# First version of a fused two-layer pre-norm GNN kernel in raw Bass: sorted-edge windows, one-hot aggregation on TensorE, ring-buffered gathers, hand-written semaphores

A Trainium2 kernel in raw Bass, reviewed for correctness before it was run.

## The reference

~~~python
import numpy as np
import jax
import jax.numpy as jnp
def _softmax(x, axis=-1):
    return jax.nn.softmax(x, axis=axis)
def _gelu(x):
    return jax.nn.gelu(x, approximate=True)
def _silu(x):
    return jax.nn.silu(x)
def _sigmoid(x):
    return jax.nn.sigmoid(x)
def _layernorm(x, axis=-1, eps=1e-05):
    m = jnp.mean(x, axis=axis, keepdims=True)
    v = jnp.var(x, axis=axis, keepdims=True)
    return (x - m) / jnp.sqrt(v + eps)
def _scatter_add(tgt, idx, src, axis=0):
    return tgt.at[idx].add(src)
def _segment_sum(src, seg, n):
    return jax.ops.segment_sum(src, seg, n)
kernel_name = 'mk_gnn_preln_d2_gnn_r8_4cfd62'
def setup_inputs(seed: int=0):
    np.random.seed(seed)
    _w = jnp.asarray
    def _rec_inputs():
        import jax
        import jax.numpy as jnp
        _gk = jax.random.key(seed)
        x = -0.0003713 + 1 * jax.random.normal(jax.random.fold_in(_gk, 1), (6250, 128), jnp.float32)
        src = jax.random.randint(jax.random.fold_in(_gk, 2), (200000,), 0, 6250, jnp.int32)
        dst = jnp.minimum((6250 * jax.random.uniform(jax.random.fold_in(_gk, 3), (200000,)) ** 2.0).astype(jnp.int32), 49999)
        _o = jnp.argsort(dst, stable=True)
        src = src[_o]
        dst = dst[_o]
        edge_attr_64 = 0.000102155 + 1.00015 * jax.random.normal(jax.random.fold_in(_gk, 11), (200000, 64), jnp.float32)
        edge_weight = jax.random.uniform(jax.random.fold_in(_gk, 13), (200000,), jnp.float32, 0.0, 0.999999)
        return (x, src, dst, edge_attr_64, edge_weight)
    x, src, dst, edge_attr_64, edge_weight = _rec_inputs()
    def _L0_gnn_setup():
        import jax, jax.numpy as jnp
        import numpy as np
        N_NODES = 12500
        N_EDGES = 62500
        IN_CH = 128
        EDGE_CH = 64
        def _glorot(key, shape):
            fan_in, fan_out = (shape[0], shape[1])
            lim = (6.0 / (fan_in + fan_out)) ** 0.5
            return jax.random.uniform(key, shape, jnp.float32, -lim, lim)
        key = jax.random.key(seed)
        ks = jax.random.split(key, 14)
        x = jax.random.normal(ks[0], (N_NODES, IN_CH), jnp.float32)
        edge_index = jax.random.randint(ks[1], (2, N_EDGES), 0, N_NODES, jnp.int64)
        edge_attr = jax.random.normal(ks[2], (N_EDGES, EDGE_CH), jnp.float32)
        timestamps = jax.random.uniform(ks[3], (N_EDGES,), jnp.float32)
        We1 = _glorot(ks[4], (EDGE_CH, 2 * EDGE_CH))
        be1 = jnp.zeros((2 * EDGE_CH,), jnp.float32)
        We2 = _glorot(ks[5], (2 * EDGE_CH, IN_CH))
        be2 = jnp.zeros((IN_CH,), jnp.float32)
        Wt = _glorot(ks[6], (1, IN_CH))
        bt = jnp.zeros((IN_CH,), jnp.float32)
        Wn1 = _glorot(ks[7], (2 * IN_CH, IN_CH))
        bn1 = jnp.zeros((IN_CH,), jnp.float32)
        Wn2 = _glorot(ks[8], (IN_CH, IN_CH))
        bn2 = jnp.zeros((IN_CH,), jnp.float32)
        return {'x': x, 'edge_index': edge_index, 'edge_attr': edge_attr, 'timestamps': timestamps, 'We1': We1, 'be1': be1, 'We2': We2, 'be2': be2, 'Wt': Wt, 'bt': bt, 'Wn1': Wn1, 'bn1': bn1, 'Wn2': Wn2, 'bn2': bn2}
    _L0_gnn_all = _L0_gnn_setup()
    _L0_gnn_in = {k: v for k, v in _L0_gnn_all.items() if k in ('We1', 'be1', 'We2', 'be2', 'Wt', 'bt', 'Wn1', 'bn1', 'Wn2', 'bn2')}
    del _L0_gnn_all
    def _L1_gnn_setup():
        import jax, jax.numpy as jnp
        import numpy as np
        N_NODES = 6250
        key = jax.random.key(seed)
        ks = jax.random.split(key, 5)
        d_in, d_out = (128, 128)
        x = jax.random.normal(ks[0], (N_NODES, d_in), dtype=jnp.float32)
        edge_index = jax.random.randint(ks[1], (2, 100000), 0, N_NODES, dtype=jnp.int64)
        W1 = jax.random.normal(ks[2], (d_in, d_out), dtype=jnp.float32) * (1.0 / np.sqrt(d_in))
        b1 = jnp.zeros((d_out,), dtype=jnp.float32)
        W2 = jax.random.normal(ks[3], (d_out, d_out), dtype=jnp.float32) * (1.0 / np.sqrt(d_out))
        b2 = jnp.zeros((d_out,), dtype=jnp.float32)
        return {'x': x, 'edge_index': edge_index, 'W1': W1, 'b1': b1, 'W2': W2, 'b2': b2}
    _L1_gnn_all = _L1_gnn_setup()
    _L1_gnn_in = {k: v for k, v in _L1_gnn_all.items() if k in ('W1', 'b1', 'W2', 'b2')}
    del _L1_gnn_all
    return {'x': x, 'src': src, 'dst': dst, 'edge_attr_64': edge_attr_64, 'edge_weight': edge_weight, 'L0_gnn_We1': _L0_gnn_in['We1'], 'L0_gnn_be1': _L0_gnn_in['be1'], 'L0_gnn_We2': _L0_gnn_in['We2'], 'L0_gnn_be2': _L0_gnn_in['be2'], 'L0_gnn_Wt': _L0_gnn_in['Wt'], 'L0_gnn_bt': _L0_gnn_in['bt'], 'L0_gnn_Wn1': _L0_gnn_in['Wn1'], 'L0_gnn_bn1': _L0_gnn_in['bn1'], 'L0_gnn_Wn2': _L0_gnn_in['Wn2'], 'L0_gnn_bn2': _L0_gnn_in['bn2'], 'L1_gnn_W1': _L1_gnn_in['W1'], 'L1_gnn_b1': _L1_gnn_in['b1'], 'L1_gnn_W2': _L1_gnn_in['W2'], 'L1_gnn_b2': _L1_gnn_in['b2']}
def reference(x, src, dst, edge_attr_64, edge_weight, L0_gnn_We1, L0_gnn_be1, L0_gnn_We2, L0_gnn_be2, L0_gnn_Wt, L0_gnn_bt, L0_gnn_Wn1, L0_gnn_bn1, L0_gnn_Wn2, L0_gnn_bn2, L1_gnn_W1, L1_gnn_b1, L1_gnn_W2, L1_gnn_b2):
    import jax
    import jax.numpy as jnp
    def _L0_gnn_ref(x, edge_index, edge_attr, timestamps, We1, be1, We2, be2, Wt, bt, Wn1, bn1, Wn2, bn2):
        import jax, jax.numpy as jnp
        import numpy as np
        N_NODES = 12500
        N_EDGES = 62500
        IN_CH = 128
        EDGE_CH = 64
        def _glorot(key, shape):
            fan_in, fan_out = (shape[0], shape[1])
            lim = (6.0 / (fan_in + fan_out)) ** 0.5
            return jax.random.uniform(key, shape, jnp.float32, -lim, lim)
        ts = timestamps[:, None]
        ef = jax.nn.relu(edge_attr @ We1 + be1) @ We2 + be2
        tw = jax.nn.sigmoid(ts @ Wt + bt)
        ef = ef * tw
        row, col = (edge_index[0], edge_index[1])
        combined = jnp.concatenate([x[row], ef], axis=1)
        msg = jax.nn.relu(combined @ Wn1 + bn1) @ Wn2 + bn2
        out = jax.ops.segment_sum(msg, col, num_segments=x.shape[0])
        return out + x
    def _L1_gnn_ref(x, edge_index, W1, b1, W2, b2):
        import jax, jax.numpy as jnp
        import numpy as np
        N_NODES = 6250
        src, dst = (edge_index[0], edge_index[1])
        agg = jax.ops.segment_sum(x[src], dst, num_segments=x.shape[0])
        h = x + agg
        h = jax.nn.relu(h @ W1 + b1)
        h = h @ W2 + b2
        return jax.nn.relu(h)
    edge_index = jnp.stack([src, dst])
    h = jnp.maximum(_layernorm(x, axis=-1), 0.0)
    x = x + _L0_gnn_ref(h, edge_index, edge_attr_64, edge_weight, L0_gnn_We1, L0_gnn_be1, L0_gnn_We2, L0_gnn_be2, L0_gnn_Wt, L0_gnn_bt, L0_gnn_Wn1, L0_gnn_bn1, L0_gnn_Wn2, L0_gnn_bn2)
    h = jnp.maximum(_layernorm(x, axis=-1), 0.0)
    x = x + _L1_gnn_ref(h, edge_index, L1_gnn_W1, L1_gnn_b1, L1_gnn_W2, L1_gnn_b2)
    return x
_drawn_inputs = setup_inputs
def setup_inputs(seed=0):
    import zlib
    import numpy as np
    out = dict(_drawn_inputs(seed))
    spreads = {'L0_gnn_be1': (0.0, 0.1),
     'L0_gnn_be2': (0.0, 0.1),
     'L0_gnn_bt': (0.0, 0.65),
     'L0_gnn_bn1': (0.0, 0.1),
     'L0_gnn_bn2': (0.0, 0.1),
     'L1_gnn_b1': (0.0, 2.0),
     'L1_gnn_b2': (0.0, 2.0)}
    factors = {'edge_weight': 45.774, 'L0_gnn_Wt': 7.198}
    for name, (base, spread) in spreads.items():
        noise = np.random.default_rng([zlib.crc32(name.encode()), seed]).standard_normal(out[name].shape)
        drawn = base * np.exp(spread * noise) if base else spread * noise
        out[name] = jnp.asarray(drawn.astype(out[name].dtype))
    for name, factor in factors.items():
        out[name] = (out[name] * factor).astype(out[name].dtype)
    return out
~~~

## The kernel

A first version; none has passed the check yet.

The kernel runs both graph layers in one program, keeping node features and a transposed accumulator in SBUF. It multiplies node features by the upper half of Wn1 before gathering, and it applies Wn2 once per node after the segment sum. Edges are sorted by destination, so each block of 512 adds into a 64-column window through a one-hot matmul, with extra sweeps for wider blocks. A ring of four slots overlaps loads, gathers and the five engines, and every dependency is carried by a counted semaphore.

~~~python
from contextlib import ExitStack
import concourse.bass as bass
from concourse import mybir
F32 = mybir.dt.float32
F32R = mybir.dt.float32r
BF16 = mybir.dt.bfloat16
I32 = mybir.dt.int32
ALU = mybir.AluOpType
ACT = mybir.ActivationFunctionType
AX = mybir.AxisListType
P = 128
D = 128
K_EDGE = 64
N_NODES = 6250
N_EDGES = 200000
EPS = 1e-5
NT = -(-N_NODES // P)
GT = 7
NG = NT // GT
N_PAD = NT * P
assert NG * GT == NT
TB = 4
BLK = TB * P
RING = 4
NPAIR = -(-N_EDGES // (2 * BLK * RING)) * RING
NBODY = NPAIR // RING
NB = 2 * NPAIR
NTILE = NB * TB
E_PAD = NTILE * P
W_LOG2 = 6
W = 1 << W_LOG2
ACC = N_PAD + W
NBP = 98
NBJ = NB // NBP
assert NBP * NBJ == NB
MAX_SWEEPS = N_PAD // W + 1
FULL_TILES = N_EDGES // P
TAIL = N_EDGES % P
assert TAIL in (0, 32, 64, 96)
NP3 = 3
ZK = NP3 * NP3
def gnn_program(nc, x, ea, ew, src, dst_tiles, dst_blocks, We1, be1, We2, be2, Wt, bt, Wn1, bn1, Wn2, bn2,
                W1, b1, W2, b2, out):
    ctx = ExitStack()
    with ctx:
        def sb(name, shape, dt=F32):
            return ctx.enter_context(nc.sbuf_tensor(name, shape, dt))
        def sem(name):
            return ctx.enter_context(nc.semaphore(name))
        def dram(name, shape, dt=F32):
            return nc.dram_tensor(name, shape, dt, kind="Internal").ap()
        table0 = dram("table0", (N_PAD, D))
        table1 = dram("table1", (N_PAD, D))
        ew_rows = dram("ew_rows", (ZK, E_PAD), BF16)
        base_d = dram("base_d", (NB,), I32)
        span_d = dram("span_d", (NB,), I32)
        xs = sb("xs", [P, NT, D])
        nodes = sb("nodes", [P, NT, D])
        acc = sb("acc", [P, 2, ACC])
        stats = sb("stats", [P, NT, 6])
        mean = sb("mean", [P, NT])
        half = sb("half", [P, NT])
        var = sb("var", [P, NT])
        rstd = sb("rstd", [P, NT])
        shift = sb("shift", [P, NT])
        count_n = sb("count_n", [P, NT])
        stage = sb("stage", [P, GT, D])
        stage2 = sb("stage2", [P, GT, D])
        we1 = sb("we1", [P, D])
        we2 = sb("we2", [P, D])
        wn1a = sb("wn1a", [P, D])
        wn1b = sb("wn1b", [P, D])
        wn2 = sb("wn2", [P, D])
        w1 = sb("w1", [P, D])
        w2 = sb("w2", [P, D])
        cols = sb("cols", [P, 4])
        be1_c, be2_c, bt_c, b1_c = (cols[:, i:i + 1] for i in range(4))
        bn1_r = sb("bn1_r", [P, D])
        bn2_r = sb("bn2_r", [P, D])
        b2_r = sb("b2_r", [P, D])
        wt_f = sb("wt_f", [ZK, D])
        wt_p = sb("wt_p", [ZK, NP3, D], BF16)
        wt9 = sb("wt9", [ZK, D], BF16)
        ones = sb("ones", [P, P], F32R)
        iota_s = sb("iota_s", [P, W])
        ew_f = sb("ew_f", [P, E_PAD // P])
        ew_p = sb("ew_p", [P, NP3, E_PAD // P], BF16)
        dst_t = sb("dst_t", [P, NTILE], I32)
        dst_b = sb("dst_b", [NBP, NBJ, BLK], I32)
        least = sb("least", [NBP, NBJ], I32)
        span = sb("span", [NBP, NBJ], I32)
        base_first = sb("base_first", [1, NB], I32)
        base_now = sb("base_now", [1, NB], I32)
        base_all = sb("base_all", [P, NB], I32)
        span_row = sb("span_row", [1, NB], I32)
        sweeps_s = sb("sweeps_s", [1, 1], I32)
        rel = sb("rel", [P, NTILE])
        ea_s = sb("ea_s", [P, RING, BLK])
        ew_s = sb("ew_s", [ZK, RING, 2, BLK], BF16)
        idx = sb("idx", [P, RING, 2 * TB], I32)
        rows = sb("rows", [P, RING, 2, TB, D])
        hid = sb("hid", [P, 2, BLK])
        tw = sb("tw", [P, 2, BLK])
        ef = sb("ef", [P, 2, BLK])
        msg = sb("msg", [P, 2, TB, D])
        hot = sb("hot", [P, 2, TB, W], F32R)
        BANK = 512
        ps = ctx.enter_context(nc.psum_tensor("ps", [P, 8 * BANK], F32))
        p_hid = [ps[:, q * BANK:(q + 1) * BANK] for q in (0, 1)]
        p_z = ps[:, 2 * BANK:3 * BANK]
        p_ef = [ps[:, q * BANK:(q + 1) * BANK] for q in (3, 4)]
        p_pre = [ps[:, q * BANK:(q + 1) * BANK] for q in (5, 6)]
        p_agg = ps[:, 7 * BANK:7 * BANK + 4 * W].rearrange("p (q s w) -> p q s w", q=2, s=2)
        p_iota = ps[:, 7 * BANK + 4 * W:7 * BANK + 5 * W]
        p_turn = ps[:, 0:GT * D].rearrange("p (t d) -> p t d", t=GT)
        p_prod = ps[:, 2 * BANK:2 * BANK + GT * D].rearrange("p (t d) -> p t d", t=GT)
        ident = sb("ident", [P, P])
        x_loaded = [sem(f"x_loaded{g}") for g in range(NG)]
        params_loaded = sem("params_loaded")
        dst_loaded = sem("dst_loaded")
        ew_loaded = sem("ew_loaded")
        consts_made = sem("consts_made")
        base_made = sem("base_made")
        base_stored = sem("base_stored")
        base_loaded = sem("base_loaded")
        sweeps_made = sem("sweeps_made")
        ew_split = sem("ew_split")
        ew_stored = sem("ew_stored")
        wt_placed = sem("wt_placed")
        dve_chain = sem("dve_chain")
        var_made = sem("var_made")
        root_made = sem("root_made")
        stats_made = sem("stats_made")
        normed = sem("normed")
        turned = sem("turned")
        stage2_made = sem("stage2_made")
        prod_made = sem("prod_made")
        nodes_made = sem("nodes_made")
        xh_made = sem("xh_made")
        table0_stored = sem("table0_stored")
        table1_stored = sem("table1_stored")
        in_loaded = [sem(f"in_loaded{u}") for u in range(RING)]
        idx_loaded = [sem(f"idx_loaded{u}") for u in range(RING)]
        gathered = [[sem(f"gathered{u}{q}") for q in (0, 1)] for u in range(RING)]
        slot_free = sem("slot_free")
        z_done = sem("z_done")
        hid_mm = sem("hid_mm")
        ef_mm = sem("ef_mm")
        pre_mm = sem("pre_mm")
        agg_mm = sem("agg_mm")
        tw_made = sem("tw_made")
        hid_made = sem("hid_made")
        ef_made = sem("ef_made")
        pre_made = sem("pre_made")
        msg_made = sem("msg_made")
        acc_added = sem("acc_added")
        hot_made = sem("hot_made")
        rel_made = sem("rel_made")
        rel1_made = sem("rel1_made")
        x1_chain = sem("x1_chain")
        x1_stats = sem("x1_stats")
        out_chain = sem("out_chain")
        counts_moved = sem("counts_moved")
        acc_staged = sem("acc_staged")
        upd_mm = sem("upd_mm")
        x1_made = sem("x1_made")
        normed1 = sem("normed1")
        staged1 = sem("staged1")
        turned1 = sem("turned1")
        acc1_made = sem("acc1_made")
        idx1_loaded = [sem(f"idx1_loaded{u}") for u in range(RING)]
        gathered1 = [[sem(f"gathered1{u}{q}") for q in (0, 1)] for u in range(RING)]
        slot1_free = sem("slot1_free")
        hot1_made = sem("hot1_made")
        agg1_mm = sem("agg1_mm")
        acc1_added = sem("acc1_added")
        hid2_mm = sem("hid2_mm")
        hid2_made = sem("hid2_made")
        out_mm = sem("out_mm")
        out_made = sem("out_made")
        out_stored = sem("out_stored")
        N_PARAMS = 17
        block = ctx.enter_context(nc.Block())
        def group(ap, g):
            return ap[:, bass.ds(g * GT, GT)]
        def acc_group(g, which=0):
            v = acc[:, which, 0:N_PAD].rearrange("f (p t) -> f t p", t=NT)
            return v[:, bass.ds(g * GT, GT), :]
        @block.sync
        def _(sp):
            for g in range(NG):
                sp.dma_start(xs[:, g * GT:(g + 1) * GT, :],
                             x[:, g * GT * D:(g + 1) * GT * D].rearrange("p (t d) -> p t d", d=D))\
                  .then_inc(x_loaded[g], 16)
                if g == 0:
                    sp.dma_start(dst_b[:, :, :], dst_blocks).then_inc(dst_loaded, 16)
                    sp.dma_start(dst_t[:, :], dst_tiles).then_inc(dst_loaded, 16)
            for to, of in ((wn1a, Wn1[0:D, :]), (wn1b, Wn1[D:2 * D, :]), (we2, We2), (wn2, Wn2), (w1, W1), (w2, W2)):
                sp.dma_start(to[:, :], of).then_inc(params_loaded, 16)
            for q in (0, 1):
                sp.dma_start(we1[q * K_EDGE:(q + 1) * K_EDGE, :], We1).then_inc(params_loaded, 16)
            with nc.allow_non_contiguous_dma(reason="four bias columns"):
                for i, b in enumerate((be1, be2, bt, b1)):
                    sp.dma_start(cols[:, i:i + 1], b.rearrange("(p a) -> p a", a=1)).then_inc(params_loaded, 16)
            for to, b in ((bn1_r, bn1), (bn2_r, bn2), (b2_r, b2)):
                sp.dma_start(to[:, :], b.rearrange("(a d) -> a d", a=1).to_broadcast([P, D])).then_inc(params_loaded, 16)
            sp.dma_start(wt_f[:, :], Wt.to_broadcast([ZK, D])).then_inc(params_loaded, 16)
            sp.dma_start(ew_f[:, :], ew).then_inc(ew_loaded, 16)
            sp.wait_ge(base_made, 2)
            sp.dma_start(base_d.rearrange("(p j) -> p j", j=NBJ), least[:, :]).then_inc(base_stored, 16)
            sp.dma_start(span_d.rearrange("(p j) -> p j", j=NBJ), span[:, :]).then_inc(base_stored, 16)
            sp.wait_ge(base_stored, 32)
            one_row = base_d.rearrange("(a n) -> a n", a=1)
            sp.dma_start(base_first[:, :], one_row).then_inc(base_loaded, 16)
            sp.dma_start(span_row[:, :], span_d.rearrange("(a n) -> a n", a=1)).then_inc(base_loaded, 16)
            sp.dma_start(base_all[:, :], one_row.to_broadcast([P, NB])).then_inc(base_loaded, 16)
            sp.wait_ge(ew_split, 2)
            for k in range(NP3):
                for i in range(NP3):
                    sp.dma_start(ew_rows[NP3 * k + i, :].rearrange("(p c) -> p c", p=P), ew_p[:, i, :])\
                      .then_inc(ew_stored, 16)
                sp.dma_start(wt9[NP3 * k:NP3 * k + NP3, :], wt_p[NP3 * k:NP3 * k + NP3, k, :])\
                  .then_inc(wt_placed, 16)
            t0 = table0.rearrange("(p t) d -> p t d", t=NT)
            with sp.Fori(0, NG) as g:
                sp.wait_ge(nodes_made, g + 1)
                sp.dma_start(t0[:, bass.ds(g * GT, GT), :], nodes[:, bass.ds(g * GT, GT), :]).then_inc(table0_stored, 16)
            sp.wait_ge(ew_stored, 16 * ZK)
            sp.wait_ge(sweeps_made, 1)
            sweeps = sp.value_load(sweeps_s[0:1, 0:1], min_val=1, max_val=MAX_SWEEPS)
            ew_v = ew_rows.rearrange("k (n q c) -> k n q c", q=2, c=BLK)
            with sp.Fori(0, sweeps) as s:
                with sp.Fori(0, NBODY) as b:
                    for u in range(RING):
                        pair = b * RING + u
                        sp.wait_ge(slot_free, s * NPAIR + b * RING + u + 1)
                        sp.dma_start(idx[:, u, :], src[bass.ds(pair, 1), :, :].rearrange("a p t -> p (a t)"))\
                          .then_inc(idx_loaded[u], 16)
                        sp.dma_start(ea_s[:, u, :], ea[bass.ds(pair, 1), :, :].rearrange("a p c -> p (a c)"))\
                          .then_inc(in_loaded[u], 16)
                        sp.dma_start(ew_s[:, u, :, :], ew_v[:, bass.ds(pair, 1), :, :].rearrange("k a q c -> k (a q) c"))\
                          .then_inc(in_loaded[u], 16)
            sp.wait_ge(acc_added, sweeps * NB)
            sp.dma_start(count_n[:, :], acc[0:1, 1, 0:N_PAD].rearrange("a (p t) -> a p t", t=NT)).then_inc(counts_moved, 16)
            t1 = table1.rearrange("(p t) d -> p t d", t=NT)
            with sp.Fori(0, NG) as g:
                sp.wait_ge(normed1, g + 1)
                sp.dma_start(t1[:, bass.ds(g * GT, GT), :], nodes[:, bass.ds(g * GT, GT), :]).then_inc(table1_stored, 16)
            with sp.Fori(0, sweeps) as s:
                with sp.Fori(0, NBODY) as b:
                    for u in range(RING):
                        pair = b * RING + u
                        sp.wait_ge(slot1_free, s * NPAIR + b * RING + u + 1)
                        sp.dma_start(idx[:, u, :], src[bass.ds(pair, 1), :, :].rearrange("a p t -> p (a t)"))\
                          .then_inc(idx1_loaded[u], 16)
            ov = out.rearrange("p (t d) -> p t d", d=D)
            with sp.Fori(0, NG) as g:
                sp.wait_ge(out_made, g + 1)
                sp.dma_start(ov[:, bass.ds(g * GT, GT), :], xs[:, bass.ds(g * GT, GT), :]).then_inc(out_stored, 16)
            sp.wait_ge(out_stored, 16 * NG)
        @block.gpsimd
        def _(pool):
            pool.memset(ident[:, :], 0.0).then_inc(consts_made, 1)
            pool.memset(ones[:, :].bitcast(F32), 1.0).then_inc(consts_made, 1)
            pool.iota(iota_s[:, :], pattern=[[1, W]], base=0, channel_multiplier=0,
                      allow_small_or_imprecise_dtypes=True).then_inc(consts_made, 1)
            pool.wait_ge(consts_made, 3)
            pool.affine_select(out=ident[:, :], in_=ident[:, :], compare_op=ALU.not_equal, fill=1.0,
                               base=0, pattern=[[-1, P]], channel_multiplier=1).then_inc(consts_made, 1)
            pool.wait_ge(sweeps_made, 1)
            sweeps = pool.value_load(sweeps_s[0:1, 0:1], min_val=1, max_val=MAX_SWEEPS)
            def gathers(table, loaded, free, landed):
                with pool.Fori(0, sweeps * NBODY) as b:
                    for u in range(RING):
                        pool.wait_ge(free, b * RING + u + 1)
                        pool.wait_ge(loaded[u], b * 16 + 16)
                        for q in (0, 1):
                            for t in range(TB):
                                at = q * TB + t
                                pool.indirect_dma_start(
                                    rows[:, u, q, t, :], None, table,
                                    bass.IndirectOffsetOnAxis(ap=idx[:, u, at:at + 1], axis=0))\
                                    .then_inc(landed[u][q], 16)
            pool.wait_ge(table0_stored, 16 * NG)
            gathers(table0, idx_loaded, slot_free, gathered)
            pool.wait_ge(table1_stored, 16 * NG)
            gathers(table1, idx1_loaded, slot1_free, gathered1)
        @block.scalar
        def _(act):
            def root(which):
                act.wait_ge(var_made, which)
                act.activation(var[:, :], var[:, :], ACT.Sqrt).then_inc(root_made, 1)
            root(1)
            act.wait_ge(stats_made, 1)
            with act.Fori(0, NG) as g:
                for u in range(GT):
                    if u == 0:
                        act.wait_ge(turned, g + 1)
                        act.wait_ge(xh_made, g + 1)
                    t = g * GT + u
                    i = act.activation(stage[:, u, :], xs[:, bass.ds(t, 1), :].rearrange("p a d -> p (a d)"), ACT.Relu,
                                       bias=shift[:, bass.ds(t, 1)], scale=rstd[:, bass.ds(t, 1)])
                i.then_inc(normed, 1)
            act.wait_ge(sweeps_made, 1)
            sweeps = act.value_load(sweeps_s[0:1, 0:1], min_val=1, max_val=MAX_SWEEPS)
            def sigmoid(q, n):
                act.wait_ge(z_done, n)
                act.activation(tw[:, q, :], p_z, ACT.Sigmoid, bias=bt_c).then_inc(tw_made, 1)
            def hidden(q, n):
                act.wait_ge(hid_mm, n)
                act.activation(hid[:, q, :], p_hid[q], ACT.Relu, bias=be1_c).then_inc(hid_made, 1)
            def message(q, n):
                act.wait_ge(pre_made, n)
                m = msg[:, q, :, :].rearrange("p t d -> p (t d)")
                act.activation(m, m, ACT.Relu).then_inc(msg_made, 1)
            def pair_step(b, u, first):
                n = b * (2 * RING) + 2 * u
                if not first:
                    act.wait_ge(ef_made, n)
                sigmoid(0, n + 1)
                hidden(0, n + 1)
                if not first:
                    message(0, n - 1)
                hidden(1, n + 2)
                sigmoid(1, n + 2)
                if not first:
                    message(1, n)
            act.wait_ge(params_loaded, 16 * N_PARAMS)
            for u in range(RING):
                pair_step(0, u, u == 0)
            with act.Fori(1, sweeps * NBODY) as b:
                for u in range(RING):
                    pair_step(b, u, False)
            message(0, sweeps * NB)
            message(1, sweeps * NB)
            act.wait_ge(acc_added, sweeps * NB)
            with act.Fori(0, NG) as g:
                act.wait_ge(upd_mm, g + 1)
                act.activation(stage[:, :, :], acc_group(g), ACT.Copy).then_inc(acc_staged, 1)
            root(2)
            act.wait_ge(stats_made, 2)
            with act.Fori(0, NG) as g:
                for u in range(GT):
                    t = g * GT + u
                    i = act.activation(nodes[:, bass.ds(t, 1), :].rearrange("p a d -> p (a d)"),
                                       xs[:, bass.ds(t, 1), :].rearrange("p a d -> p (a d)"), ACT.Relu,
                                       bias=shift[:, bass.ds(t, 1)], scale=rstd[:, bass.ds(t, 1)])
                i.then_inc(normed1, 1)
            with act.Fori(0, NG) as g:
                act.wait_ge(hid2_mm, g + 1)
                act.wait_ge(out_mm, g + 1)
                act.activation(stage[:, :, :], p_turn, ACT.Relu, bias=b1_c).then_inc(hid2_made, 1)
        @block.tensor
        def _(pe):
            pe.wait_ge(consts_made, 4)
            pe.wait_ge(params_loaded, 16 * N_PARAMS)
            pe.sem_inc(turned, 1)
            with pe.Fori(0, NG) as g:
                pe.wait_ge(normed, g + 1)
                pe.wait_ge(stage2_made, g + 1)
                for u in range(GT):
                    i = pe.transpose(p_turn[:, u, :], stage[:, u, :], ident[:, :])
                i.then_inc(turned, 1)
                pe.wait_ge(stage2_made, g + 2)
                pe.wait_ge(nodes_made, g + 1)
                for u in range(GT):
                    i = pe.matmul(p_prod[:, u, :], stage2[:, u, :], wn1a[:, :], start=True, stop=True)
                i.then_inc(prod_made, 1)
            pe.wait_ge(sweeps_made, 1)
            sweeps = pe.value_load(sweeps_s[0:1, 0:1], min_val=1, max_val=MAX_SWEEPS)
            hot_f = hot[:, :, :, :].bitcast(F32)
            def weight_product(u, q):
                pe.matmul(p_z, wt9[:, :], ew_s[:, u, q, :], start=True, stop=True).then_inc(z_done, 1)
            def hidden_product(u, q):
                k = slice(q * K_EDGE, (q + 1) * K_EDGE)
                pe.matmul(p_hid[q], we1[k, :], ea_s[k, u, :], start=True, stop=True).then_inc(hid_mm, 1)
            def edge_product(q, n):
                pe.wait_ge(hid_made, n)
                pe.matmul(p_ef[q], we2[:, :], hid[:, q, :], start=True, stop=True).then_inc(ef_mm, 1)
            def message_product(q, n):
                pe.wait_ge(ef_made, n)
                for t in range(TB):
                    i = pe.matmul(p_pre[q][:, t * D:(t + 1) * D], ef[:, q, t * P:(t + 1) * P], wn1b[:, :],
                                  start=True, stop=True)
                i.then_inc(pre_mm, 1)
            def aggregate(n):
                pe.wait_ge(msg_made, n)
                pe.wait_ge(hot_made, n)
                for q in (0, 1):
                    for t in range(TB):
                        pe.matmul(p_agg[:, q, 0, :], msg[:, q, t, :], hot_f[:, q, t, :],
                                  start=(t == 0), stop=(t == TB - 1))
                    for t in range(TB):
                        i = pe.matmul(p_agg[:, q, 1, :], ones[:, :], hot[:, q, t, :],
                                      start=(t == 0), stop=(t == TB - 1))
                i.then_inc(agg_mm, 1)
            def pair_step(b, u, first):
                n = b * (2 * RING) + 2 * u
                pe.wait_ge(in_loaded[u], b * 32 + 32)
                weight_product(u, 0)
                hidden_product(u, 0)
                hidden_product(u, 1)
                edge_product(0, n + 1)
                pe.wait_ge(tw_made, n + 1)
                weight_product(u, 1)
                edge_product(1, n + 2)
                if not first:
                    aggregate(n)
                message_product(0, n + 1)
                message_product(1, n + 2)
            pe.wait_ge(wt_placed, 16 * NP3)
            pe.wait_ge(nodes_made, NG + 1)
            for u in range(RING):
                pair_step(0, u, u == 0)
            with pe.Fori(1, sweeps * NBODY) as b:
                for u in range(RING):
                    pair_step(b, u, False)
            aggregate(sweeps * NB)
            pe.sem_inc(upd_mm, 1)
            with pe.Fori(0, NG) as g:
                pe.wait_ge(acc_staged, g + 1)
                pe.wait_ge(x1_made, g + 1)
                for u in range(GT):
                    i = pe.matmul(p_prod[:, u, :], stage[:, u, :], wn2[:, :], start=True, stop=True)
                i.then_inc(upd_mm, 1)
            with pe.Fori(0, NG) as g:
                pe.wait_ge(staged1, g + 1)
                pe.wait_ge(acc1_made, g + 1)
                for u in range(GT):
                    i = pe.transpose(p_turn[:, u, :], stage2[:, u, :], ident[:, :])
                i.then_inc(turned1, 1)
            pe.sem_inc(slot1_free, RING)
            with pe.Fori(0, sweeps * NBODY) as b:
                for u in range(RING):
                    n = b * (2 * RING) + 2 * u
                    pe.wait_ge(hot1_made, n + 2)
                    for q in (0, 1):
                        pe.wait_ge(gathered1[u][q], b * (16 * TB) + 16 * TB)
                        for t in range(TB):
                            i = pe.matmul(p_agg[:, q, 0, :], rows[:, u, q, t, :], hot_f[:, q, t, :],
                                          start=(t == 0), stop=(t == TB - 1))
                    i.then_inc(agg1_mm, 1)
                    pe.sem_inc(slot1_free, 1)
            pe.wait_ge(acc1_added, sweeps * NB)
            pe.sem_inc(out_mm, 1)
            with pe.Fori(0, NG) as g:
                h = acc_group(g)
                pe.wait_ge(hid2_made, g + 1)
                pe.matmul(p_turn[:, 0:4, :], w1[:, :], h[:, 0:4, :], start=True, stop=True)
                pe.matmul(p_turn[:, 4:GT, :], w1[:, :], h[:, 4:GT, :], start=True, stop=True).then_inc(hid2_mm, 1)
                pe.wait_ge(hid2_made, g + 2)
                pe.wait_ge(out_made, g + 1)
                for u in range(GT):
                    i = pe.matmul(p_prod[:, u, :], stage[:, u, :], w2[:, :], start=True, stop=True)
                i.then_inc(out_mm, 1)
        @block.vector
        def _(dve):
            step = [0]
            def chain(instruction):
                step[0] += 1
                return instruction.then_inc(dve_chain, 1)
            def settle():
                dve.wait_ge(dve_chain, step[0])
            chain(dve.memset(acc[:, :, :], 0.0))
            chain(dve.memset(stats[:, :, :], 0.0))
            dve.wait_ge(dst_loaded, 32)
            chain(dve.tensor_reduce(least[:, :], dst_b[:, :, :], AX.X, ALU.min))
            chain(dve.tensor_reduce(span[:, :], dst_b[:, :, :], AX.X, ALU.max))
            settle()
            dve.tensor_tensor(span[:, :], span[:, :], least[:, :], ALU.subtract).then_inc(base_made, 2)
            dve.wait_ge(ew_loaded, 16)
            dve.wait_ge(params_loaded, 16 * N_PARAMS)
            for whole, parts in ((ew_f, ew_p), (wt_f, wt_p)):
                for i in range(NP3):
                    last = dve.tensor_copy(parts[:, i, :], whole[:, :])
                    if i < NP3 - 1:
                        chain(last)
                        settle()
                        chain(dve.tensor_tensor(whole[:, :], whole[:, :], parts[:, i, :], ALU.subtract))
                        settle()
                last.then_inc(ew_split, 1)
            def layer_norm_scales(which):
                m_even, s_even, m_odd, s_odd = (stats[:, :, i] for i in (1, 2, 4, 5))
                chain(dve.tensor_tensor(mean[:, :], m_even, m_odd, ALU.add))
                chain(dve.tensor_tensor(half[:, :], m_even, m_odd, ALU.subtract))
                chain(dve.tensor_tensor(var[:, :], s_even, s_odd, ALU.add))
                settle()
                chain(dve.tensor_scalar(mean[:, :], mean[:, :], 0.5, None, ALU.mult))
                chain(dve.tensor_scalar(half[:, :], half[:, :], 0.5, None, ALU.mult))
                settle()
                chain(dve.tensor_tensor(half[:, :], half[:, :], half[:, :], ALU.mult))
                settle()
                chain(dve.scalar_tensor_tensor(out=var[:, :], in0=var[:, :], scalar=1.0 / D, in1=half[:, :],
                                               op0=ALU.mult, op1=ALU.add))
                settle()
                dve.tensor_scalar(var[:, :], var[:, :], EPS, None, ALU.add).then_inc(var_made, 1)
                dve.wait_ge(root_made, which)
                chain(dve.reciprocal(rstd[:, :], var[:, :]))
                settle()
                dve.scalar_tensor_tensor(out=shift[:, :], in0=mean[:, :], scalar=-1.0, in1=rstd[:, :],
                                         op0=ALU.mult, op1=ALU.mult).then_inc(stats_made, 1)
            for g in range(NG):
                dve.wait_ge(x_loaded[g], 16)
                for t in range(g * GT, (g + 1) * GT):
                    i = dve.bn_stats(stats[:, t, :], xs[:, t, :])
            chain(i)
            settle()
            layer_norm_scales(1)
            dve.sem_inc(stage2_made, 1)
            dve.sem_inc(nodes_made, 1)
            dve.sem_inc(xh_made, 1)
            dve.wait_ge(params_loaded, 16 * N_PARAMS)
            bn1_g = bn1_r[:, :].rearrange("p (a d) -> p a d", a=1).to_broadcast([P, GT, D])
            with dve.Fori(0, NG) as g:
                dve.wait_ge(normed, g + 1)
                dve.tensor_tensor(group(xs, g), group(xs, g), stage[:, :, :], ALU.add).then_inc(xh_made, 1)
                dve.wait_ge(turned, g + 2)
                dve.tensor_copy(stage2[:, :, :], p_turn).then_inc(stage2_made, 1)
                dve.wait_ge(prod_made, g + 1)
                dve.tensor_tensor(group(nodes, g), p_prod, bn1_g, ALU.add).then_inc(nodes_made, 1)
            dve.wait_ge(base_loaded, 48)
            chain(dve.tensor_reduce(sweeps_s[:, :], span_row[:, :], AX.X, ALU.max))
            settle()
            chain(dve.tensor_scalar(sweeps_s[:, :], sweeps_s[:, :], W_LOG2, None, ALU.logical_shift_right))
            settle()
            dve.tensor_scalar(sweeps_s[:, :], sweeps_s[:, :], 1, None, ALU.add).then_inc(sweeps_made, 1)
            dve.wait_ge(sweeps_made, 1)
            sweeps = dve.value_load(sweeps_s[0:1, 0:1], min_val=1, max_val=MAX_SWEEPS)
            chain(dve.tensor_copy(p_iota, iota_s[:, :]))
            def first_windows():
                chain(dve.tensor_copy(base_now[:, :], base_first[:, :]))
                chain(dve.tensor_tensor(rel[:, :].rearrange("p (n t) -> p n t", t=TB),
                                        dst_t[:, :].rearrange("p (n t) -> p n t", t=TB),
                                        base_all[:, :].rearrange("p (n a) -> p n a", a=1).to_broadcast([P, NB, TB]),
                                        ALU.subtract))
                settle()
                chain(dve.memset(rel[:, FULL_TILES + (TAIL > 0):NTILE], -float(2 * N_PAD)))
                if TAIL:
                    chain(dve.memset(rel[TAIL:P, FULL_TILES:FULL_TILES + 1], -float(2 * N_PAD)))
                settle()
            def next_windows(done, n):
                dve.tensor_scalar(rel[:, :], rel[:, :], float(W), None, ALU.subtract).then_inc(done, 1)
                dve.tensor_scalar(base_now[:, :], base_now[:, :], W, N_PAD, ALU.add, ALU.min).then_inc(done, 1)
                dve.wait_ge(done, n * 2 + 2)
            iota_t = p_iota.rearrange("p (a w) -> p a w", a=1).to_broadcast([P, TB, W])
            def one_hot(b, u, q):
                at = b * (RING * 2 * TB) + (2 * u + q) * TB
                r = rel[:, bass.ds(at, TB)].rearrange("p (t a) -> p t a", a=1).to_broadcast([P, TB, W])
                return dve.tensor_tensor(hot[:, q, :, :], iota_t, r, ALU.is_equal)
            first_windows()
            dve.sem_inc(slot_free, RING)
            def window_base(blk):
                return dve.value_load(base_now[0:1, bass.ds(blk, 1)], min_val=0, max_val=N_PAD)
            def add_sums(total, blk, pairs):
                dve.wait_ge(agg_mm, pairs)
                for q in (0, 1):
                    at = window_base(blk + q)
                    to = acc[:, :, bass.ds(at, W)]
                    dve.wait_ge(acc_added, total + q)
                    dve.tensor_tensor(to, p_agg[:, q, :, :], to, ALU.add).then_inc(acc_added, 1)
            def pair_step(s, b, u, first):
                total = s * NB + b * (2 * RING) + 2 * u
                for q in (0, 1):
                    dve.wait_ge(ef_mm, total + q + 1)
                    dve.wait_ge(tw_made, total + q + 1)
                    dve.scalar_tensor_tensor(out=ef[:, q, :], in0=p_ef[q], scalar=be2_c, in1=tw[:, q, :],
                                             op0=ALU.add, op1=ALU.mult).then_inc(ef_made, 1)
                if not first:
                    add_sums(total - 2, b * (2 * RING) + 2 * u - 2, s * NPAIR + b * RING + u)
                for q in (0, 1):
                    one_hot(b, u, q).then_inc(hot_made, 1)
                for q in (0, 1):
                    dve.wait_ge(pre_mm, total + q + 1)
                    dve.wait_ge(gathered[u][q], (s * NBODY + b) * (16 * TB) + 16 * TB)
                    dve.tensor_tensor(msg[:, q, :, :].rearrange("p t d -> p (t d)"), p_pre[q],
                                      rows[:, u, q, :, :].rearrange("p t d -> p (t d)"), ALU.add)\
                       .then_inc(pre_made, 1)
                dve.wait_ge(pre_made, total + 2)
                dve.sem_inc(slot_free, 1)
            with dve.Fori(0, sweeps) as s:
                for u in range(RING):
                    pair_step(s, 0, u, u == 0)
                with dve.Fori(1, NBODY) as b:
                    for u in range(RING):
                        pair_step(s, b, u, False)
                add_sums(s * NB + NB - 2, NB - 2, s * NPAIR + NPAIR)
                dve.wait_ge(acc_added, s * NB + NB)
                next_windows(rel_made, s)
            dve.sem_inc(x1_made, 1)
            dve.wait_ge(counts_moved, 16)
            bn2_g = bn2_r[:, :].rearrange("p (a d) -> p a d", a=1).to_broadcast([P, GT, D])
            with dve.Fori(0, NG) as g:
                c = count_n[:, bass.ds(g * GT, GT)].rearrange("p (t a) -> p t a", a=1).to_broadcast([P, GT, D])
                dve.tensor_tensor(stage2[:, :, :], bn2_g, c, ALU.mult).then_inc(x1_chain, 1)
                dve.wait_ge(x1_chain, g * 2 + 1)
                dve.tensor_tensor(group(xs, g), group(xs, g), stage2[:, :, :], ALU.add).then_inc(x1_chain, 1)
                dve.wait_ge(upd_mm, g + 2)
                dve.wait_ge(x1_chain, g * 2 + 2)
                dve.tensor_tensor(group(xs, g), group(xs, g), p_prod, ALU.add).then_inc(x1_made, 1)
                dve.wait_ge(x1_made, g + 2)
                for u in range(GT):
                    t = g * GT + u
                    i = dve.bn_stats(stats[:, bass.ds(t, 1), :].rearrange("p a s -> p (a s)"),
                                     xs[:, bass.ds(t, 1), :].rearrange("p a d -> p (a d)"))
                i.then_inc(x1_stats, 1)
            dve.wait_ge(x1_stats, NG)
            layer_norm_scales(2)
            dve.sem_inc(acc1_made, 1)
            with dve.Fori(0, NG) as g:
                dve.wait_ge(normed1, g + 1)
                dve.tensor_copy(stage2[:, :, :], group(nodes, g)).then_inc(staged1, 1)
                dve.wait_ge(turned1, g + 1)
                dve.tensor_copy(acc_group(g), p_turn).then_inc(acc1_made, 1)
            first_windows()
            dve.wait_ge(acc1_made, NG + 1)
            def add_sums1(total, blk, pairs):
                dve.wait_ge(agg1_mm, pairs)
                for q in (0, 1):
                    at = window_base(blk + q)
                    to = acc[:, 0, bass.ds(at, W)]
                    dve.wait_ge(acc1_added, total + q)
                    dve.tensor_tensor(to, p_agg[:, q, 0, :], to, ALU.add).then_inc(acc1_added, 1)
            def pair_step1(s, b, u):
                total = s * NB + b * (2 * RING) + 2 * u
                for q in (0, 1):
                    one_hot(b, u, q).then_inc(hot1_made, 1)
                add_sums1(total, b * (2 * RING) + 2 * u, s * NPAIR + b * RING + u + 1)
            with dve.Fori(0, sweeps) as s:
                with dve.Fori(0, NBODY) as b:
                    for u in range(RING):
                        pair_step1(s, b, u)
                dve.wait_ge(acc1_added, s * NB + NB)
                next_windows(rel1_made, s)
            dve.sem_inc(hid2_made, 1)
            dve.sem_inc(out_made, 1)
            b2_g = b2_r[:, :].rearrange("p (a d) -> p a d", a=1).to_broadcast([P, GT, D])
            with dve.Fori(0, NG) as g:
                dve.wait_ge(out_mm, g + 2)
                dve.tensor_tensor(stage2[:, :, :], p_prod, b2_g, ALU.add).then_inc(out_chain, 1)
                dve.wait_ge(out_chain, g + 1)
                dve.scalar_tensor_tensor(out=group(xs, g), in0=stage2[:, :, :], scalar=0.0, in1=group(xs, g),
                                         op0=ALU.max, op1=ALU.add).then_inc(out_made, 1)
def kernel(x, src, dst, edge_attr_64, edge_weight, **w):
    import numpy as np
    import concourse.bacc as bacc
    from concourse.bass_utils import run_bass_kernel_spmd
    x, src, dst, ea, ew = (np.asarray(a) for a in (x, src, dst, edge_attr_64, edge_weight))
    extra = E_PAD - N_EDGES
    src = np.pad(src, (0, extra))
    dst = np.pad(dst, (0, extra), mode="edge")
    ea = np.pad(ea, ((0, extra), (0, 0)))
    arrays = {
        "x": np.pad(x, ((0, N_PAD - N_NODES), (0, 0))).reshape(P, NT * D),
        "ea": ea.reshape(NPAIR, 2, BLK, K_EDGE).transpose(0, 1, 3, 2).reshape(NPAIR, P, BLK),
        "ew": np.pad(ew, (0, extra)).reshape(P, E_PAD // P),
        "src": src.reshape(NPAIR, 2 * TB, P).transpose(0, 2, 1),
        "dst_tiles": dst.reshape(NTILE, P).T,
        "dst_blocks": dst.reshape(NBP, NBJ, BLK),
    }
    names = {"We1": "L0_gnn_We1", "be1": "L0_gnn_be1", "We2": "L0_gnn_We2", "be2": "L0_gnn_be2", "Wt": "L0_gnn_Wt",
             "bt": "L0_gnn_bt", "Wn1": "L0_gnn_Wn1", "bn1": "L0_gnn_bn1", "Wn2": "L0_gnn_Wn2", "bn2": "L0_gnn_bn2",
             "W1": "L1_gnn_W1", "b1": "L1_gnn_b1", "W2": "L1_gnn_W2", "b2": "L1_gnn_b2"}
    for short, name in names.items():
        arrays[short] = np.asarray(w[name])
    arrays = {k: np.ascontiguousarray(a) for k, a in arrays.items()}
    nc = bacc.Bacc("TRN2", target_bir_lowering=False, num_devices=1)
    args = {k: nc.dram_tensor(f"in_{k}", a.shape, mybir.dt.from_np(a.dtype), kind="ExternalInput").ap()
            for k, a in arrays.items()}
    out = nc.dram_tensor("out", (P, NT * D), F32, kind="ExternalOutput").ap()
    gnn_program(nc, **args, out=out)
    r = run_bass_kernel_spmd(nc, [{f"in_{k}": a for k, a in arrays.items()}], core_ids=[0])
    return r.results[0]["out"].reshape(N_PAD, D)[:N_NODES]
~~~

## The check

The check is the build for the chip, then a run in the instruction-level simulator with its race detector on. The run must end, and the outputs must be finite and agree with the reference within bounds. The ways it can end:

A. it passes
B. a data race: two accesses to the same memory (SBUF, PSUM or DRAM) that nothing orders, a PSUM bank conflict among them
C. a semaphore race: a wait that different increments can meet, or an increment or clear that is not ordered with a wait and can change what the wait sees
D. deadlock or hang: instructions wait on each other for ever, whether the build finds the cycle, the simulator stops, or the run times out
E. NaN or inf turns up in an output or on the way
F. wrong values: finite, but they differ from the reference by more than the check allows
G. a read of memory that was never written or still holds another tile's data, or an access out of bounds
H. the build refuses the kernel: no space, an operand or instruction that the hardware rules do not allow, or a check of the builder such as low-precision accumulation
I. the chip stops the program with an error

## The review, before the run

**Setup counts (the riskiest part: one total gates three engines).** `N_PARAMS = 17`, and DVE, ACT and PE each wait `params_loaded, 16 * N_PARAMS`, which is 272. The increments all come from SyncE:
- the tuple `wn1a, wn1b, we2, wn2, w1, w2`: 6
- the two halves of `we1`: 2
- the columns `be1, be2, bt, b1`: 4
- `bn1_r, bn2_r, b2_r`: 3
- `wt_f`: 1

That is 16 DMAs of 16, so the total is 256. `ew_f` increments `ew_loaded`, the index loads increment `dst_loaded`, and nothing else touches `params_loaded`. A DMA adds exactly its stated 16, so 272 is never reached.

**Who stops.** DVE passes `base_made` and `ew_loaded`, then blocks before the bf16 split. `ew_split`, `var_made` and `sweeps_made` therefore never rise. SyncE stops at `sp.wait_ge(ew_split, 2)` and ACT at `root(1)`. Pool stops at `sweeps_made`, and PE at its own `params_loaded` wait. No engine can release another.

**Could something fail before that?**
- `dst_b` and `dst_t` are covered by the full count of 32. `least` and `span` are settled on `dve_chain` before the subtraction.
- `base_d` and `span_d` are stored after `base_made` and read back after `base_stored` reaches 32.
- Pool's `ident`, `ones` and `iota_s` are finished at `consts_made` 3, before the in-place `affine_select`.
- No PSUM access happens before the stall, and no value can turn non-finite.

**Space.** The SBUF tensors sum to about 212,390 bytes per partition. The Trainium skill's "SBUF — State Buffer" page gives about 208 KiB usable, or 212,992 bytes. Small tensors round up by perhaps 250 bytes, so it fits narrowly. PSUM is exactly 8 banks. Semaphores number under the 256 on the core, of which some are reserved.

**Rest of the program, assuming the wait were met.**
- Ring: `slot_free` starts at 4 and rises once per pair, after both `gathered` waits and `pre_made`. Refilling `idx`, `rows`, `ea_s` and `ew_s` is covered.
- `p_z` is one bank. The second product waits `tw_made` n+1. The next pair's product follows `message_product`, whose `ef_made` implies `tw_made` n+2.
- Bank 7 holds `p_agg` and `p_iota`. DVE reads `p_iota` only after its `agg_mm` wait, and PE writes again only after both `hot_made` increments. The accumulation groups run one after another, so a `start` clears no open group.
- `add_sums` windows may overlap, and they are chained through `acc_added` with counts 0 to 391.
- Near the end of the edge list, 512 sorted edges span about 32 nodes. One sweep is expected. The largest window end, 6249 + 64, is below `ACC` = 6336.
- Tail: 1562 full tiles plus 64 edges. Padding is set to `-2*N_PAD`, so it matches no one-hot column.
- Layout: node = p*49 + t in `x`, the tables, `acc_group` and the output. Nine bf16 products rebuild the edge-weight product.
- Algebra: Wn2 after the sum with `count_n * bn2` is exact, and the residual h is added to `xs` in the first loop.

**Remaining build doubt.** The `count_n` DMA pairs a [128, 49] destination with a [1, 128, 49] source, and SBUF is nearly full. Either could be refused, but both look intended and workable.

**Least trusted place:** `N_PARAMS = 17` against the SyncE load list.

Chances: A 1%, B 2%, C 2%, D 88%, E 0.5%, F 0.5%, G 1%, H 4.5%, I 0.5%.

Forecast: D

## The result

The version deadlocked.

~~~text
DeadlockException: Deadlock detected!
simulate(): machine quiescent with 18 timeline(s) still parked — deadlock:
  core 0 I-1023: parked on SemWait { wait: SyncWait { sync_type: semaphore, id: 107, ant_name: Some("params_loaded"), wait_mode: sem_ge_imm, wait_value: Some(272), wait_reg: None }, receive_overhead_ns: 12 }
  core 0 I-1559: parked on SemWait { wait: SyncWait { sync_type: semaphore, id: 107, ant_name: Some("params_loaded"), wait_mode: sem_ge_imm, wait_value: Some(272), wait_reg: None }, receive_overhead_ns: 7 }
  core 0 I-1561: parked on DeviceAcquire { device: Engine { engine: DVE, component: WAIT_STAGE }, role: OTHER, parts: DeviceParts { mask: 65535, mode: 0 } }
  core 0 I-1563: parked on DeviceAcquire { device: Engine { engine: DVE, component: WAIT_STAGE }, role: OTHER, parts: DeviceParts { mask: 65535, mode: 0 } }
  core 0 I-1565: parked on DeviceAcquire { device: Engine { engine: DVE, component: WAIT_STAGE }, role: OTHER, parts: DeviceParts { mask: 65535, mode: 0 } }
  core 0 I-1567: parked on DeviceAcquire { device: Engine { engine: DVE, component: WAIT_STAGE }, role: OTHER, parts: DeviceParts { mask: 65535, mode: 0 } }
  core 0 I-1568: parked on DeviceAcquire { device: Engine { engine: DVE, component: WAIT_STAGE }, role: OTHER, parts: DeviceParts { mask: 65535, mode: 0 } }
  core 0 I-1570: parked on DeviceAcquire { device: Engine { engine: DVE, component: WAIT_STAGE }, role: OTHER, parts: DeviceParts { mask: 65535, mode: 0 } }
  core 0 I-1572: parked on DeviceAcquire { device: Engine { engine: DVE, component: WAIT_STAGE }, role: OTHER, parts: DeviceParts { mask: 65535, mode: 0 } }
  core 0 I-1574: parked on DeviceAcquire { device: Engine { engine: DVE, component: WAIT_STAGE }, role: OTHER, parts: DeviceParts { mask: 65535, mode: 0 } }
  core 0 I-1580: parked on DeviceAcquire { device: Engine { engine: DVE, component: ISSUE_QUEUE }, role: OTHER, parts: DeviceParts { mask: 65535, mode: 0 } }
  core 0 I-330: parked on SemWait { wait: SyncWait { sync_type: semaphore, id: 114, ant_name: Some("sweeps_made"), wait_mode: sem_ge_imm, wait_value: Some(1), wait_reg: None }, receive_overhead_ns: 8 }
  core 0 I-597: parked on SemWait { wait: SyncWait { sync_type: semaphore, id: 119, ant_name: Some("var_made"), wait_mode: sem_ge_imm, wait_value: Some(1), wait_reg: None }, receive_overhead_ns: 8 }
  core 0 I-600: parked on DeviceAcquire { device: Engine { engine: Activation, component: WAIT_STAGE }, role: OTHER, parts: DeviceParts { mask: 65535, mode: 0 } }
  core 0 I-86: parked o
~~~

## The repair

A later version passed the same check. Against the failing version:

~~~diff
--- before.py
+++ after.py
@@ -142,6 +142,7 @@
         in_loaded = [sem(f"in_loaded{u}") for u in range(RING)]
         idx_loaded = [sem(f"idx_loaded{u}") for u in range(RING)]
         gathered = [[sem(f"gathered{u}{q}") for q in (0, 1)] for u in range(RING)]
+        pairs_begun = sem("pairs_begun")
         slot_free = sem("slot_free")
         z_done = sem("z_done")
         hid_mm = sem("hid_mm")
@@ -172,14 +173,13 @@
         gathered1 = [[sem(f"gathered1{u}{q}") for q in (0, 1)] for u in range(RING)]
         slot1_free = sem("slot1_free")
         hot1_made = sem("hot1_made")
-        agg1_mm = sem("agg1_mm")
         acc1_added = sem("acc1_added")
         hid2_mm = sem("hid2_mm")
         hid2_made = sem("hid2_made")
         out_mm = sem("out_mm")
         out_made = sem("out_made")
         out_stored = sem("out_stored")
-        N_PARAMS = 17
+        N_PARAMS = 16
         block = ctx.enter_context(nc.Block())
         def group(ap, g):
             return ap[:, bass.ds(g * GT, GT)]
@@ -223,7 +223,7 @@
                   .then_inc(wt_placed, 16)
             t0 = table0.rearrange("(p t) d -> p t d", t=NT)
             with sp.Fori(0, NG) as g:
-                sp.wait_ge(nodes_made, g + 1)
+                sp.wait_ge(nodes_made, g + 2)
                 sp.dma_start(t0[:, bass.ds(g * GT, GT), :], nodes[:, bass.ds(g * GT, GT), :]).then_inc(table0_stored, 16)
             sp.wait_ge(ew_stored, 16 * ZK)
             sp.wait_ge(sweeps_made, 1)
@@ -255,7 +255,7 @@
                           .then_inc(idx1_loaded[u], 16)
             ov = out.rearrange("p (t d) -> p t d", d=D)
             with sp.Fori(0, NG) as g:
-                sp.wait_ge(out_made, g + 1)
+                sp.wait_ge(out_made, g + 2)
                 sp.dma_start(ov[:, bass.ds(g * GT, GT), :], xs[:, bass.ds(g * GT, GT), :]).then_inc(out_stored, 16)
             sp.wait_ge(out_stored, 16 * NG)
         @block.gpsimd
@@ -274,6 +274,7 @@
                     for u in range(RING):
                         pool.wait_ge(free, b * RING + u + 1)
                         pool.wait_ge(loaded[u], b * 16 + 16)
+                        pool.sem_inc(pairs_begun, 1)
                         for q in (0, 1):
                             for t in range(TB):
                                 at = q * TB + t
@@ -439,8 +440,7 @@
                         for t in range(TB):
                             i = pe.matmul(p_agg[:, q, 0, :], rows[:, u, q, t, :], hot_f[:, q, t, :],
                                           start=(t == 0), stop=(t == TB - 1))
-                    i.then_inc(agg1_mm, 1)
-                    pe.sem_inc(slot1_free, 1)
+                    i.then_inc(slot1_free, 1)
             pe.wait_ge(acc1_added, sweeps * NB)
             pe.sem_inc(out_mm, 1)
             with pe.Fori(0, NG) as g:
@@ -552,9 +552,9 @@
             def window_base(blk):
                 return dve.value_load(base_now[0:1, bass.ds(blk, 1)], min_val=0, max_val=N_PAD)
             def add_sums(total, blk, pairs):
+                starts = [window_base(blk + q) for q in (0, 1)]
                 dve.wait_ge(agg_mm, pairs)
-                for q in (0, 1):
-                    at = window_base(blk + q)
+                for q, at in enumerate(starts):
                     to = acc[:, :, bass.ds(at, W)]
                     dve.wait_ge(acc_added, total + q)
                     dve.tensor_tensor(to, p_agg[:, q, :, :], to, ALU.add).then_inc(acc_added, 1)
@@ -614,9 +614,9 @@
             first_windows()
             dve.wait_ge(acc1_made, NG + 1)
             def add_sums1(total, blk, pairs):
-                dve.wait_ge(agg1_mm, pairs)
-                for q in (0, 1):
-                    at = window_base(blk + q)
+                starts = [window_base(blk + q) for q in (0, 1)]
+                dve.wait_ge(slot1_free, pairs + RING)
+                for q, at in enumerate(starts):
                     to = acc[:, 0, bass.ds(at, W)]
                     dve.wait_ge(acc1_added, total + q)
                     dve.tensor_tensor(to, p_agg[:, q, 0, :], to, ALU.add).then_inc(acc1_added, 1)
~~~

## Which parts matter

Each of these was run through the same check:

- the repair without its part at lines 226 to 226 (from `sp.wait_ge(nodes_made, g + 1)`) of the failing version: read memory that it had not written, or went out of bounds ("RuntimeError: Attempt to read data for sbuf tensor nodes (id: 7) accessed memory that's uninitialized")
- the repair without its part at lines 258 to 277 (from `sp.wait_ge(out_made, g + 1)`) of the failing version: failed with a data race ("RaceCondition: Single-core race (core 0) / WRITE(xs) without proper synchronization with prior op READ(xs) that updates out_stored to 16, but this WRITE only waited on out_stored >= 0. The prior op is SDMA packets on HWDGE queue of SP (qSPDynamicHW) engines 0,1,2,3,4,5,6,7,8,9,10,11,12,13,14,15 (#842 on engine 0). / Prior Instruction I-315 :  SP DMACopy out=[dt.float32@out_set:R[SP_tmp_311][[6272, 128], [1, 896]], R64[SP_bcreg1_lo:SP_bcreg1_hi]] in=[dt.float32@xs_set:R[SP_tmp_313][[6272, 128], [1, 896]], R64[SP_bcreg1_lo:SP_bcreg1_hi]] queue=qSPDynamicHW")
- only the part of the repair at lines 145 to 145 (from `slot_free = sem("slot_free")`) of the failing version: deadlocked, as before
- only the part of the repair at lines 226 to 226 (from `sp.wait_ge(nodes_made, g + 1)`) of the failing version: deadlocked, as before
- only the part of the repair at lines 442 to 443 (from `i.then_inc(agg1_mm, 1)`) of the failing version: deadlocked, as before
- only the part of the repair at lines 555 to 619 (from `dve.wait_ge(agg_mm, pairs)`) of the failing version: deadlocked, as before

## Why

**The fault.** `N_PARAMS = 17` does not match the loads it counts. SyncE issues 16 DMAs that increment `params_loaded`:
- 6 weight matrices;
- 2 halves of `we1`;
- 4 bias columns;
- 3 broadcast rows;
- `wt_f`.

Each adds 16, so the semaphore stops at 256. The waits ask for `16 * N_PARAMS`, which is 272. The tool prints that number for `params_loaded`, in two parked instructions.

**Order of events.** In DVE's code the increment of `base_made` comes first, then the wait for `ew_loaded`, then `dve.wait_ge(params_loaded, 16 * N_PARAMS)`. The increments of `ew_split`, `var_made` and `sweeps_made` all come later.

SyncE has issued all 16 loads before its first wait. It passes `base_made` and the loads behind it, then stops at `sp.wait_ge(ew_split, 2)`. It has no further parameter load to issue.

ACT stops in `root(1)` at `var_made`, before its own parameter wait. Pool stops at `sweeps_made`. PE passes `consts_made` and stops at its own `params_loaded` wait.

The report shows `var_made` 1 and `sweeps_made` 1 parked, and a queue of DVE instructions held at `WAIT_STAGE`. These fit ACT, Pool and the instructions behind DVE's wait. The report is cut off, so SyncE's wait is not printed.

**The cure.** `N_PARAMS = 16` makes the wait 256. That is the full total, reached only when every load has landed, so this line cures the fault rather than silencing the check. No run isolates it. The four runs of single parts that leave it out all deadlocked as before. The two runs of the repair less another part got past the stall. One reached the read of `nodes`, and the other reached the final store of `xs`.

**Two further faults behind it.** Both concern a semaphore seeded with one extra increment.
- `dve.sem_inc(nodes_made, 1)` comes before the loop, so group g is finished at g + 2. The store's `sp.wait_ge(nodes_made, g + 1)` is met by the seed at g = 0. Without the change to `g + 2`, the simulator stopped on an uninitialised read of `nodes`.
- `dve.sem_inc(out_made, 1)` does the same to the store of `xs`. Without that part of the repair, the race detector reported a write of `xs` (by the code, DVE's) against the store's read.

PE's waits on the same semaphores at `g + 1` are right. They ask whether the previous group's `p_prod` has been read, and the seed stands for "nothing to read yet".

**Not settled.** The part at lines 258 to 277 also adds `pool.sem_inc(pairs_begun, 1)`. Nothing in the diff waits on `pairs_begun`, and the race message concerns the store's read of `xs` and its semaphore `out_stored`, so it fits the store wait. No run separates the two.

The second-layer change moves the `slot1_free` increment from a separate `pe.sem_inc` onto the last matmul and drops `agg1_mm`. The other change reads both window bases before the wait. Neither has to do with the deadlock. Whether the check needs either was not run.

By the code and these two runs, the two changed store waits are needed with `N_PARAMS = 16`. Whether these three lines alone would pass was not run.

## On a chip

Yes: by the code, `params_loaded` can never exceed 256, so DVE and PE would wait for ever and the run would time out. The Trainium skill's "Debugging Trainium Hangs" page lists unsatisfiable semaphore waits among the causes of a hang. With the count corrected but the two store waits left at `g + 1`, the code would let `table0` and `out` be stored before their data is ready; no chip run is shown.

## The review in hindsight

The review was right, and the deciding step was to list the `params_loaded` DMAs and total them: "That is 16 DMAs of 16, so the total is 256." It also placed each engine's stop correctly in code order.

There is a real gap under "Rest of the program, assuming the wait were met." That list covers the ring, PSUM banks and windows, but not SyncE's store loops for `table0` and `out`. Both wait `g + 1` on semaphores that DVE has already raised once: `dve.sem_inc(nodes_made, 1)` and `dve.sem_inc(out_made, 1)`. Setting the seed against the wait at g = 0 would have shown both stores starting early. The runs without those parts failed at just those places.

Of the two slot semaphores the list checks only `slot_free`, which follows a wait on `pre_made`. It says nothing of `slot1_free`, raised by a separate `pe.sem_inc` after the matmul. The repair changes that line, though no run shows that the check needed it.

## What to carry to other kernels

When a wait uses a hand-kept total, count the increments in the issuing code, broadcasts and halves included, and compare the product with the wait.

When a semaphore is seeded so that a first trip can pass, work out trip 0 for every waiter. With a seed of one, a single buffer and one increment per trip, one that asks "is the buffer free" wants g + 1, while one that asks "is the data ready" wants g + 2.

A deadlock near the start hides everything after it, so go on checking as if the wait were met; here at least two more faults lay behind it.
